# A change to a kernel

A Trainium2 kernel in raw Bass. Each change is traced through the code before it is run; then its result is given, and at the end why.

## The inputs

From the reference program:

~~~python
kernel_name = 'mk_prb_d1_jaxref_r8_3a9162'
~~~

The reference program's inputs, by name, type and shape:

~~~text
L0_attn_x: float32 [8, 512, 128]
L0_attn_norm_w: float32 [128]
L0_attn_in_proj_w: float32 [512, 128]
L0_attn_conv_w: float32 [256, 1, 4]
L0_attn_conv_b: float32 [256]
L0_attn_x_proj_w: float32 [40, 256]
L0_attn_dt_proj_w: float32 [256, 8]
L0_attn_dt_proj_b: float32 [256]
L0_attn_A_log: float32 [256, 16]
L0_attn_D_param: float32 [256]
L0_attn_out_proj_w: float32 [128, 256]
L0_ffn_w_router: float32 [8, 128]
L0_ffn_w_gate: float32 [8, 128, 352]
L0_ffn_w_up: float32 [8, 128, 352]
L0_ffn_w_down: float32 [8, 352, 128]
~~~

## The kernel

This version passes the check below. Parts that the changes do not touch are left out, as marked.

~~~python
import numpy as np
import concourse.bass as bass
from concourse import mybir
from contextlib import ExitStack
FP32 = mybir.dt.float32
BF16 = mybir.dt.bfloat16
ALU = mybir.AluOpType
ACT = mybir.ActivationFunctionType
AX = mybir.AxisListType
def build(nc, x, norm_w, w_in, conv_w, conv_b, x_proj, x_proj_r, dt_proj, dt_b, a_log, d_par, w_out,
          w_router, w_gate, w_up, w_down, ident, rank8, before, steps, pick, x_slots, y_slots, out):
    P = 128
    NB, T, H = 8, 512, 128
    TT = T // P
    NT = NB * TT
    NH = 2
    C = NH * P
    S = 16
    K = conv_w.shape[0]
    R = dt_proj.shape[0]
    E, F = w_gate.shape[0], w_gate.shape[2]
    FC = [(f, min(128, F - f)) for f in range(0, F, 128)]
    NJ = 72
    assert NJ * P >= 2 * NT * P + E * (P - 1) and x_slots.shape[0] == NJ * P
    MB = NJ // (NB - 2)
    KB = 96
    ND = 4
    NG = 4
    LN_EPS = 1e-5
    RMS_EPS = float(np.finfo(np.float32).eps)
    ST_LN, ST_RMS, ST_NORM, ST_TOP, ST_SEL, ST_SLOT, ST_TILE = 7, 15, 20, 33, 34, 55, 59
    ctx = ExitStack()
    with ctx:
        def sb(name, shape, dt=FP32):
            return ctx.enter_context(nc.sbuf_tensor(name, shape, dt))
        def sem(name):
            return ctx.enter_context(nc.semaphore(name))
        id_sb = sb("id_sb", [P, P])
# ... lines 39 to 52 left out
        wg_sb = sb("wg_sb", [P, E, F])
        wu_sb = sb("wu_sb", [P, E, F])
        wd_sb = sb("wd_sb", [P, E, 3, H])
# ... lines 56 to 78 left out
        texp = sb("texp", [1, NJ], mybir.dt.int32)
        acc = x_sb
        xs = [sb(f"xs{i}", [P, H]) for i in range(2)]
        xT = sb("xT", [P, P])
        th = sb("th", [P, F])
        ga = sb("ga", [P, F])
        hid = sb("hid", [P, F])
        hidT = sb("hidT", [P, len(FC), P])
        ys = [sb(f"ys{i}", [P, H]) for i in range(2)]
# ... lines 88 to 91 left out
        b_row = [sb(f"b_row{i}", [KB, T], BF16) for i in range(2)]
        b_rem = sb("b_rem", [KB, T])
        b_mid = sb("b_mid", [KB, T], BF16)
        b_all = sb("b_all", [P, 2, T])
        pick_sb = sb("pick_sb", [KB, S])
        pick_bf = sb("pick_bf", [KB, S, P], BF16)
# ... lines 98 to 120 left out
        bank = [ctx.enter_context(nc.psum_tensor(f"bank{i}", [P, 512], FP32)) for i in range(8)]
        DBU = bank[0:2]
        HT = [bank[2 + q][:, :].rearrange("p (a c) -> p a c", a=2) for q in range(2)]
        YB = bank[2:4]
        FB = bank[4:6]
        GB, UB = bank[6], bank[7]
        TB = (bank[0:2], bank[6:8])
        names = """in_small in_taps in_x0 in_x1 in_x2 in_x3 in_moe fill w_scaled ones xn_c rk_mm scat xs_in0 xs_in1 xt_mm xt_rdy th_rdy ga_rdy hid_rdy hq_mm hq_rdy dn_mm ys_rdy ys_out0 ys_out1 gat0 gat1 gat2 gat3 comb dbuT_a sp_corr a_ready stats_bn st rms_rt xn_w xh_w xn_pe xnT_a xnT_c xh_pe xhT_c
                   lgmm lg_c rt exp_rt rt_p x_pad acc_w g_mm u_mm
                   bb_mm bb_cp dbu_p pick_rdy pick_dve br_mm br_hi br_rem br_mid br_rdy dbu_rdy da_rdy h_rdy ht_rdy y_acc
# ... lines 131 to 133 left out
        BEGIN = {"o_mm": 1, "hid_rdy": 1, "hq_rdy": 1, "dn_mm": 1, "u_mm": 1, "ga_rdy": 1, "hq_mm": 1, "ys_rdy": 1,
                 "ys_out0": 16, "ys_out1": 16, "xh_pe": 2, "xn_pe": 2, "xnT_a": 2, "xhT_c": 2, "lgmm": 2 * TT, "bb_cp": 2, "dbu_p": 4}
        def begin(eng, *mine):
            for name in mine:
                eng.sem_inc(s[name], BEGIN[name])
        def wait(eng, name, val):
            val = val + BEGIN.get(name, 0)
            if isinstance(val, int) and val <= 0:
                return
            eng.wait_ge(s[name], val)
        MOE = [k for k in range(S) if k % 4 != 3]
        assert len(MOE) == MB and MB % 2 == 0
        def tile_of(b, k):
            return (b - 1) * MB + sum(m < k for m in MOE)
        def par_of(k):
            return sum(m < k for m in MOE) % 2
        def half_of(b, k):
            return (b - 1) * (MB // 2) + sum(m < k for m in MOE) // 2
        MSTEPS = (NB - 2) * S
        Z_STEP = {8: 1, 9: 0}
# ... lines 154 to 156 left out
        SMALL = 16 * 16
        NX, XT = 4, NT // 4
        zblk = g_sb[:, 0, 0:P]
        @block.sync
        def _(sp):
# ... lines 162 to 165 left out
            sp.wait_ge(s["in_small"], SMALL)
            sp.wait_ge(s[f"in_x{NX - 1}"], 16)
            sp.dma_start(x_slots.rearrange("(p a) h -> p (a h)", p=P).rearrange("p (r c) -> p r c", c=P),
                         zblk[:, :].unsqueeze(1).to_broadcast([P, NJ, P])).then_inc(s["fill"], 16)
            sp.dma_start(wg_sb[:, :, :], w_gate.rearrange("e h f -> h e f")).then_inc(s["in_moe"], 16)
            sp.dma_start(wu_sb[:, :, :], w_up.rearrange("e h f -> h e f")).then_inc(s["in_moe"], 16)
            for c, (f0, fn) in enumerate(FC):
                sp.dma_start(wd_sb[0:fn, :, c, :], w_down[:, f0:f0 + fn, :].rearrange("e f h -> f e h")).then_inc(s["in_moe"], 16)
            def load(j, q):
                wait(sp, "xt_mm", j - 1)
                sp.dma_start(xs[q][:, :], x_slots[bass.ds(j * P, P), :]).then_inc(s[f"xs_in{q}"], 16)
            def store(j, q):
                wait(sp, "ys_rdy", j + 1)
                sp.dma_start(y_slots[bass.ds(j * P, P), :], ys[q][:, :]).then_inc(s[f"ys_out{q}"], 16)
            sp.wait_ge(s["scat"], 16 * 2 * NT)
            load(0, 0)
            load(1, 1)
            store(0, 0)
            with sp.Fori(1, NJ // 2) as i:
                load(2 * i, 0)
                store(2 * i - 1, 1)
                load(2 * i + 1, 1)
                store(2 * i, 0)
            store(NJ - 1, 1)
            for b in range(NB):
                if b < NB - 1:
                    sp.wait_ge(s["comb"], 2 * TT * (b + 1))
                else:
                    sp.wait_ge(s["o_rdy"], NB)
                sp.dma_start(out_v[:, b * TT:(b + 1) * TT, :], acc[:, b * TT:(b + 1) * TT, :]).then_inc(s["o_out"], 16)
            sp.wait_ge(s["o_out"], 16 * NB)
        def remainder(eng, ops, b):
            eng.wait_ge(s["sp_corr"], b + 1)
            ops.tensor_tensor(sp_m[:, :, :], sp_m[:, :, :], sp_y[:, :, :], ALU.subtract).then_inc(s["sp_rem"], 1)
        def softplus(eng, ops, b, q):
            eng.wait_ge(s["sp_rem"], b + 1)
            eng.wait_ge(s["sp_ln"], b + 1)
            wait(eng, "da_rdy", 2 * S * (b - 1))
            ops.tensor_tensor(delta[q][:, :, :], sp_l[:, :, :], sp_m[:, :, :], ALU.add).then_inc(s["delta_rdy"], 1)
        def input_scale(eng, ops, b, q):
            eng.wait_ge(s["delta_rdy"], b + 1)
            if not isinstance(b, int):
                eng.wait_ge(s["dut_mm"], 2)
            ops.tensor_tensor(du[q][:, :, :], delta[q][:, :, :], u_sb[q][:, :, :], ALU.mult).then_inc(s["du_rdy"], 1)
        @block.scalar
        def _(act):
# ... lines 212 to 224 left out
            def turned(b, q):
                bn, bh = TB[q]
                wait(act, "xn_pe", b + 1)
                wait(act, "lgmm", TT * (b - 1))
                nc.scalar.activation(xnT_st[q], bn[:, :], ACT.Copy).then_inc(s["xnT_a"], 1)
                wait(act, "xh_pe", b + 1)
                nc.scalar.activation(xhT[:, bass.ds(b, 1), K - 1:], bh[:, :], ACT.Copy).then_inc(s["xhT_c"], 1)
            turned(0, 0)
            turned(1, 1)
            act.wait_ge(s["wdt_mm"], 1)
            nc.scalar.activation(wdt_sb[:, :, :].rearrange("p a c -> p (a c)"), bank[3][:, :], ACT.Copy).then_inc(s["wdt_rdy"], 1)
            with act.Fori(1, NB // 2) as j:
                turned(2 * j, 0)
# ... lines 238 to 240 left out
            def decay(b, q, k, halves=(0, 1)):
                n = b * S + k
                for hf in halves:
                    wait(act, "h_rdy", 2 * (n - ND) + hf + 1)
                    if k == 0 and hf == 0:
                        act.wait_ge(s["delta_rdy"], b + 1)
                    nc.scalar.activation(da[k % ND][:, hf, :], delta[q][:, hf, :], ACT.Exp,
                                         scale=a_sb[:, hf, k:k + 1]).then_inc(s["da_rdy"], 1)
            def scaled(b, k):
                q = b % 2
                if b == 0:
                    wait(act, "dbu_rdy", 2 * (k - 1))
                    if k == 0:
                        act.wait_ge(s["dut_rdy"], 2)
                elif k < 4:
                    act.wait_ge(s["h_rdy"], 2 * (b * S + k - 1))
                    act.wait_ge(s["dut_rdy"], 4)
                else:
                    act.wait_ge(s["dbu_rdy"], 2 * (S + k - 3))
                for t in range(TT):
                    last = nc.scalar.activation(dbuT[k % 2][:, t, :], duT[:, t, :], ACT.Copy,
                                                scale=bc_sb[q][:, t, k:k + 1])
                last.then_inc(s["dbuT_a"], 1)
            def input_turned(i):
                for c in range(2):
                    act.wait_ge(s["dut_mm"], 2 * i + c + 1)
                    nc.scalar.activation(duT[:, 2 * c:2 * c + 2, :], FB[1 - c][:, :].rearrange("p (a c) -> p a c", a=2),
                                         ACT.Copy).then_inc(s["dut_rdy"], 1)
            def b_copy(b, k):
                m = (b - 1) * S + k
                act.wait_ge(s["bb_mm"], m + 1)
                wait(act, "dbu_p", 2 * (m - 1))
                nc.scalar.activation(b_all[:, k % 2, :], DBU[k % 2][:, :], ACT.Copy).then_inc(s["bb_cp"], 1)
            def step(b, q, k, more, moe, edge):
                ahead = (b, q, k + 2) if k + 2 < S else (b + 1, 1 - q, k + 2 - S) if more else None
                after_front = k in (4, 6, 7, 8)
                if moe and after_front:
                    experts_in(b, k)
                if not edge:
                    b_copy(ahead[0], ahead[2])
                if ahead:
                    decay(*ahead)
                if moe and not after_front:
                    experts_in(b, k)
                if edge and k == 0 and not more:
                    wait(act, "dbu_p", 2 * (MSTEPS + 2))
                    input_turned(1)
                if edge and k + 1 < S and (more or k > 0):
                    scaled(b, k + 1)
                if k in Z_STEP:
                    z_gate(b, k)
                if moe:
                    experts_out(b, k)
                if more:
                    front(b + 1, 1 - q, k)
            def z_gate(b, k):
                i, hf = k - 8, Z_STEP[k]
                if i == 0:
                    wait(act, "g_rdy", 2 * b)
                act.wait_ge(s["z_mm"], 2 * b + i + 1)
                nc.scalar.activation(zs_sb[:, hf, :], FB[hf][:, :], ACT.Tanh, scale=0.5).then_inc(s["z_th"], 1)
            def experts_in(b, k):
                j, here, prev = tile_of(b, k), k in MOE, k - 1 in MOE
                if prev:
                    wait(act, "hq_mm", j)
                    wait(act, "dn_mm", j - 1)
                    nc.scalar.activation(hidT[:, :, :].rearrange("p c t -> p (c t)"), GB[:, 0:len(FC) * P],
                                         ACT.Copy).then_inc(s["hq_rdy"], 1)
                if here:
                    act.wait_ge(s["xt_mm"], j + 1)
                    wait(act, "u_mm", j)
                    nc.scalar.activation(xT[:, :], UB[:, 0:P], ACT.Copy).then_inc(s["xt_rdy"], 1)
            def experts_out(b, k):
                j, here, prev = tile_of(b, k), k in MOE, k - 1 in MOE
                if prev:
                    q = 1 - par_of(k) if here else par_of(k - 1)
                    wait(act, "dn_mm", j)
                    wait(act, f"ys_out{q}", 16 * half_of(b, k - 1))
                    nc.scalar.activation(ys[q][:, :], UB[:, 0:H], ACT.Copy).then_inc(s["ys_rdy"], 1)
                if here:
                    act.wait_ge(s["g_mm"], j + 1)
                    wait(act, "ga_rdy", j)
                    nc.scalar.activation(th[:, :], GB[:, 0:F], ACT.Tanh, scale=0.5).then_inc(s["th_rdy"], 1)
            def front(b, q, k):
                if k == 3:
                    wait(act, "g_sum", 2 * (b - 1))
                    wait(act, "du_rdy", b - 1)
                    for hf in range(NH):
                        act.wait_ge(s["xc_mm"], 2 * b + hf + 1)
                        nc.scalar.activation(u_sb[q][:, hf, :], FB[hf][:, :], ACT.Silu,
                                             bias=cb_sb[:, hf:hf + 1]).then_inc(s["u_rdy"], 1)
                if k in (5, 6):
                    hf = k - 5
                    if hf == 0:
                        wait(act, "delta_rdy", b)
                    act.wait_ge(s["v_mm"], 2 * b + hf + 1)
                    nc.scalar.activation(sp_m[:, hf, :], FB[hf][:, :], ACT.Relu, bias=dtb_sb[:, hf:hf + 1])
                    nc.scalar.activation(sp_y[:, hf, :], FB[hf][:, :], ACT.Abs,
                                         bias=dtb_sb[:, hf:hf + 1]).then_inc(s["v_out"], 1)
                    act.wait_ge(s["v_out"], 2 * b + hf + 1)
                    nc.scalar.activation(sp_y[:, hf, :], sp_y[:, hf, :], ACT.Exp, scale=-1.0).then_inc(s["sp_exp"], 1)
                if k == 7:
                    act.wait_ge(s["bc_mm"], b + 1)
                    nc.scalar.activation(bc_sb[q][:, :, :], FB[0][:, 0:TT * 2 * S].rearrange("p (t c) -> p t c", t=TT),
                                         ACT.Copy).then_inc(s["bc_rdy"], 1)
                    act.wait_ge(s["sp_w"], b + 1)
                    nc.scalar.activation(sp_l[:, :, :], sp_d[:, :, :], ACT.Ln).then_inc(s["sp_ln"], 1)
                if k == 11:
                    act.wait_ge(s["br_mm"], b)
                    nc.scalar.activation(b_row[q][:, :], FB[0][0:KB, :], ACT.Copy).then_inc(s["br_hi"], 1)
                if k == 13:
                    act.wait_ge(s["br_rem"], b)
                    nc.scalar.activation(b_row[q][32:64, :], b_rem[32:64, :], ACT.Copy)
                    nc.scalar.activation(b_mid[64:96, :], b_rem[64:96, :], ACT.Copy).then_inc(s["br_mid"], 1)
            for k in range(9):
                front(0, 0, k)
# ... lines 357 to 359 left out
            scaled(0, 0)
            for k in range(S):
                step(0, 0, k, True, False, True)
            b_copy(1, 0)
            b_copy(1, 1)
            with act.Fori(0, (NB - 2) // 2) as j:
                for k in range(S):
# ... lines 367 to 372 left out
        def _(pool):
            begin(pool, "dbu_p")
            with nc.allow_non_contiguous_dma(reason="taps over all partitions"):
                pool.dma_start(cw_sb[:, :, :].rearrange("p k c -> p (k c)"),
                               conv_w.rearrange("(a k) c -> a (k c)", a=1).to_broadcast([P, K * C])).then_inc(s["in_taps"], 16)
            nc.gpsimd.memset(xhT[:, :, 0:K - 1], 0.0).then_inc(s["x_pad"], 1)
            nc.gpsimd.memset(xb_sb[:, :, :], 0.0).then_inc(s["pick_rdy"], 1)
            nc.gpsimd.memset(ones_sb[:, :], 1.0).then_inc(s["ones"], 1)
            nc.gpsimd.memset(zero_sb[:, :], 0.0).then_inc(s["ones"], 1)
            nc.gpsimd.memset(zblk, 0.0).then_inc(s["ones"], 1)
            pool.wait_ge(s["in_small"], SMALL)
            pool.wait_ge(s["in_taps"], 16)
# ... lines 385 to 395 left out
            with pool.Fori(0, NB) as b:
                pool.wait_ge(s["xn_w"], b * TT + TT)
                nc.gpsimd.tensor_tensor(acc[:, bass.ds(b * TT, TT), :], x_sb[:, bass.ds(b * TT, TT), :],
                                        xn_all[:, bass.ds(b * TT, TT), :], ALU.add).then_inc(s["acc_w"], 1)
            def scaled(b, q, k):
                m, n = (b - 1) * S + k, b * S + k
                if k == 0:
                    pool.wait_ge(s["du_rdy"], b + 1)
                wait(pool, "bb_cp", m + 1)
                pool.wait_ge(s["h_rdy"], 2 * (n - 1))
                for hf in range(NH):
                    nc.gpsimd.tensor_tensor(dbu[k % 2][:, hf, :], du[q][:, hf, :], b_all[:, k % 2, :],
                                            ALU.mult).then_inc(s["dbu_p"], 1)
            def step(b, q, k, more, back, edge):
                if not edge:
                    if k + 1 < S:
                        scaled(b, q, k + 1)
                    else:
                        scaled(b + 1, 1 - q, 0)
                elif not more and k == 0:
                    scaled(b, q, 1)
                if back and k == 2:
                    gate(b - 1, 1 - q)
                if more:
                    front(b + 1, 1 - q, k)
            def gate(b, q):
                for hf in range(NH):
                    pool.wait_ge(s["g_sum"], 2 * b + hf + 1)
                    if hf == 0:
                        pool.wait_ge(s["z_rdy"], 2 * b + 2)
                    nc.gpsimd.tensor_tensor(g_sb[:, hf, :], g_sb[:, hf, :], zs_sb[:, hf, :], ALU.mult).then_inc(s["g_rdy"], 1)
            def front(b, q, k):
                if k == 9:
                    remainder(pool, nc.gpsimd, b)
                if k == 10:
                    softplus(pool, nc.gpsimd, b, q)
                if k == 11:
                    input_scale(pool, nc.gpsimd, b, q)
            def scatter(n0, n1):
                for n in range(n0, n1):
                    for c in range(2):
                        nc.gpsimd.indirect_dma_start(x_slots, bass.IndirectOffsetOnAxis(ap=slot[:, c, n:n + 1], axis=0),
                                                     xn_all[:, n, :], None).then_inc(s["scat"], 16)
            def gather(n):
                wait(pool, "comb", 2 * (n - NG + 1))
                for c in range(2):
                    nc.gpsimd.indirect_dma_start(yg[:, n % NG, c, :], None, y_slots,
                                                 bass.IndirectOffsetOnAxis(ap=slot[:, c, n:n + 1], axis=0)).then_inc(s[f"gat{n % NG}"], 16)
            pool.wait_ge(s["st"], ST_SLOT)
            pool.wait_ge(s["fill"], 16)
            scatter(0, NT)
            pool.wait_ge(s["dbu_rdy"], 2 * S)
            scaled(1, 1, 0)
            with pool.Fori(0, (NB - 2) // 2) as j:
                for k in range(S):
                    step(2 * j + 1, 1, k, True, True, False)
                for k in range(S):
                    step(2 * j + 2, 0, k, True, True, False)
            wait(pool, "ys_out0", 16 * NJ // 2)
            wait(pool, "ys_out1", 16 * NJ // 2)
            pool.wait_ge(s["sp_rem"], NB)
            for k in range(S):
# ... lines 458 to 462 left out
        def _(dve):
            begin(dve, "hid_rdy", "ga_rdy")
            cnt = [0]
            def st(ins):
                cnt[0] += 1
                ins.then_inc(s["st"], 1)
                dve.wait_ge(s["st"], cnt[0])
# ... lines 470 to 476 left out
            def inverse_root(dst, roots):
                dve.wait_ge(s["rms_rt"], roots)
                st(nc.vector.reciprocal(dst[:, :], root[:, :]))
                st(nc.vector.tensor_tensor(a[:, :], dst[:, :], dst[:, :], ALU.mult))
                st(nc.vector.tensor_tensor(a[:, :], a[:, :], v1[:, :], ALU.mult))
                st(nc.vector.tensor_scalar(a[:, :], a[:, :], -0.5, 1.5, ALU.mult, ALU.add))
                st(nc.vector.tensor_tensor(dst[:, :], dst[:, :], a[:, :], ALU.mult))
# ... lines 484 to 497 left out
            def norm(b, q):
                for t in range(TT):
                    i = b * TT + t
                    nc.vector.tensor_scalar(xn_all[:, bass.ds(i, 1), :], x_sb[:, bass.ds(i, 1), :], mean[:, bass.ds(i, 1)],
                                            rstd[:, bass.ds(i, 1)], ALU.subtract, ALU.mult).then_inc(s["xn_w"], 1)
                wait(dve, "xh_pe", b - 1)
                for t in range(TT):
                    i = b * TT + t
                    dve.wait_ge(s["xn_w"], i + 1)
                    nc.vector.tensor_scalar(xh_st[q][:, t, :], xn_all[:, bass.ds(i, 1), :], rms[:, bass.ds(i, 1)], None,
                                            ALU.mult).then_inc(s["xh_w"], 1)
# ... lines 509 to 511 left out
            dve.wait_ge(s["in_small"], SMALL)
            nc.vector.tensor_copy(pick_bf[:, :, :], pick_sb[:, :].unsqueeze(2).to_broadcast([KB, S, P])).then_inc(s["pick_dve"], 1)
            wait(dve, "lgmm", NT)
            bcast = lambda v: v[:, :].unsqueeze(2).to_broadcast([P, NT, E])
# ... lines 516 to 566 left out
            def scans(b, k):
                n = b * S + k
                first, last = isinstance(b, int) and b == 0, isinstance(b, int) and b == NB - 1
                for hf in range(NH):
                    dve.wait_ge(s["da_rdy"], 2 * n + hf + 1)
                    if first or last and k > 1:
                        dve.wait_ge(s["dbu_rdy"], 2 * (k if first else S + k - 2) + hf + 1)
                        inp = DBU[hf][:, :]
                    else:
                        wait(dve, "dbu_p", 2 * (n - S) + hf + 1)
                        inp = dbu[k % 2][:, hf, :]
                    if hf == 0:
                        wait(dve, "ht_rdy", 2 * (n - 1))
                    nc.vector.tensor_tensor_scan(h_sb[k % 2][:, hf, :], da[k % ND][:, hf, :], inp, 0.0,
                                                 ALU.mult, ALU.add).then_inc(s["h_rdy"], 1)
            def sums(b, q, k):
                n = b * S + k
                for t in range(TT):
                    if t % 2 == 0:
                        dve.wait_ge(s["ht_rdy"], 2 * n + t // 2 + 1)
                    ct = bc_sb[q][:, t, S + k:S + k + 1]
                    if k == 0:
                        if t == 0:
                            wait(dve, "yb_mm", 2 * b)
                        nc.vector.tensor_scalar(y_sb[:, t, :], HT[t // 2][:, t % 2, :], ct, None,
                                                ALU.mult).then_inc(s["y_acc"], 1)
                    else:
                        dve.wait_ge(s["y_acc"], TT * (n - 1) + t + 1)
                        nc.vector.scalar_tensor_tensor(y_sb[:, t, :], HT[t // 2][:, t % 2, :], ct, y_sb[:, t, :],
                                                       ALU.mult, ALU.add).then_inc(s["y_acc"], 1)
            def skip(b, q):
                wait(dve, "o_mm", b)
                for hf in range(NH):
                    dve.wait_ge(s["yb_mm"], 2 * b + hf + 1)
                    nc.vector.scalar_tensor_tensor(g_sb[:, hf, :], u_sb[q][:, hf, :], d_sb[:, hf:hf + 1], YB[hf][:, :],
                                                   ALU.mult, ALU.add).then_inc(s["g_sum"], 1)
            def store(b):
                wait(dve, "o_mm", b + 1)
                a_b = acc[:, bass.ds(b * TT, TT), :]
                nc.vector.tensor_tensor(a_b, GB[:, :].rearrange("p (t c) -> p t c", t=TT), a_b,
                                        ALU.add).then_inc(s["o_rdy"], 1)
            def experts(b, k):
                j = tile_of(b, k)
                dve.wait_ge(s["th_rdy"], j + 1)
                wait(dve, "hid_rdy", j)
                nc.vector.scalar_tensor_tensor(ga[:, :], th[:, :], 1.0, GB[:, 0:F], ALU.add, ALU.mult).then_inc(s["ga_rdy"], 1)
                wait(dve, "ga_rdy", j + 1)
                wait(dve, "u_mm", j + 1)
                wait(dve, "hq_mm", j)
                nc.vector.tensor_tensor(hid[:, :], ga[:, :], UB[:, 0:F], ALU.mult).then_inc(s["hid_rdy"], 1)
            def combine(n):
                dve.wait_ge(s[f"gat{n % NG}"], 32 * (n // NG + 1))
                if n < NT - TT:
                    dve.wait_ge(s["o_rdy"], n // TT + 1)
                for c, p in enumerate((p1, p2)):
                    if c:
                        dve.wait_ge(s["comb"], 2 * n + 1)
                    nc.vector.scalar_tensor_tensor(acc[:, n, :], yg[:, n % NG, c, :], p[:, n:n + 1], acc[:, n, :],
                                                   ALU.mult, ALU.add).then_inc(s["comb"], 1)
            def soft(b):
                dve.wait_ge(s["sp_exp"], 2 * b + 2)
                nc.vector.tensor_scalar(sp_d[:, :, :], sp_y[:, :, :], 1.0, None, ALU.add).then_inc(s["sp_w"], 1)
                dve.wait_ge(s["sp_w"], b + 1)
                nc.vector.scalar_tensor_tensor(sp_y[:, :, :], sp_d[:, :, :], -1.0, sp_y[:, :, :], ALU.add,
                                               ALU.subtract).then_inc(s["sp_corr"], 1)
            def step(b, q, k, more, back, moe):
                scans(b, k)
                if moe and k - 1 in MOE:
                    experts(b, k - 1)
                if back and k == 1:
                    skip(b - 1, 1 - q)
                if back and k == 4:
                    store(b - 1)
                if k > 0:
                    sums(b, q, k - 1)
                elif back:
                    sums(b - 1, 1 - q, S - 1)
                if more and k == 7:
                    soft(b + 1)
                if k in Z_STEP:
                    z_gate(b, k)
                if more and k in (12, 13):
                    b_rest(b + 1, 1 - q, k)
                if isinstance(b, int) and b == 0:
                    if k == 9:
                        remainder(dve, nc.vector, 1)
                    if k == 10:
                        softplus(dve, nc.vector, 1, 1)
                    if k == 11:
                        input_scale(dve, nc.vector, 1, 1)
                if not more and k > 0:
                    combine(2 * k - 2)
                    combine(2 * k - 1)
            def b_rest(b, q, k):
                if k == 12:
                    dve.wait_ge(s["br_hi"], b)
                    nc.vector.tensor_tensor(b_rem[:, :], FB[0][0:KB, :], b_row[q][:, :], ALU.subtract).then_inc(s["br_rem"], 1)
                else:
                    dve.wait_ge(s["br_mid"], b)
                    nc.vector.tensor_tensor(b_row[q][64:96, :], b_rem[64:96, :], b_mid[64:96, :],
                                            ALU.subtract).then_inc(s["br_rdy"], 1)
            def z_gate(b, k):
                i, hf = k - 8, Z_STEP[k]
                dve.wait_ge(s["z_th"], 2 * b + i + 1)
                nc.vector.scalar_tensor_tensor(zs_sb[:, hf, :], zs_sb[:, hf, :], 1.0, FB[hf][:, :], ALU.add,
                                               ALU.mult).then_inc(s["z_rdy"], 1)
# ... lines 673 to 692 left out
        def _(pe):
            begin(pe, "o_mm", "dn_mm", "u_mm", "hq_mm", "xh_pe", "xn_pe", "lgmm")
            MM = nc.tensor.matmul
            pe.wait_ge(s["in_small"], SMALL)
            def turn(b, q):
# ... lines 698 to 711 left out
                for t in range(TT):
                    MM(bank[2][:, bass.ds((b * TT + t) * E, E)], xnT_st[q][:, t * P:(t + 1) * P], wr_sb[:, :],
                       start=True, stop=True).then_inc(s["lgmm"], 1)
            turn(0, 0)
            turn(1, 1)
# ... lines 717 to 721 left out
            def dbu_turn(b, k):
                n = b * S + k
                pe.wait_ge(s["dbuT_a"], k + 1 if b == 0 else S + k - 1)
                if b > 0 and k == 2:
                    wait(pe, "bb_cp", MSTEPS + 2)
                for hf in range(NH):
                    wait(pe, "h_rdy", 2 * (n - 1) + hf + 1)
                    for t in range(TT):
                        last = nc.tensor.transpose(DBU[hf][:, t * P:(t + 1) * P], dbuT[k % 2][:, t, hf * P:(hf + 1) * P], id_sb[:, :])
                    last.then_inc(s["dbu_rdy"], 1)
            def b_spread(b, q, k):
                m = (b - 1) * S + k
                if k == 0:
                    pe.wait_ge(s["br_rdy"], b)
                wait(pe, "bb_cp", m - 1)
                MM(DBU[k % 2][:, :], pick_bf[:, k, :], b_row[q][:, :], start=True, stop=True).then_inc(s["bb_mm"], 1)
            def input_turn(b, q):
                pe.wait_ge(s["du_rdy"], b + 1)
                pe.wait_ge(s["bc_rdy"], b + 1)
                wait(pe, "z_rdy", 2 * b)
                wait(pe, "br_rem", b)
                for i in range(2):
                    for t in (2 * i, 2 * i + 1):
                        for hf in range(NH):
                            last = nc.tensor.transpose(FB[1 - i][:, (t % 2) * C + hf * P:(t % 2) * C + (hf + 1) * P],
                                                       du[q][:, hf, t * P:(t + 1) * P], id_sb[:, :])
                    last.then_inc(s["dut_mm"], 1)
            def h_turn(b, k, parts=(0, 1)):
                n = b * S + k
                pe.wait_ge(s["h_rdy"], 2 * n + 2)
                if k == 0:
                    wait(pe, "g_sum", 2 * b)
                for i in parts:
                    wait(pe, "y_acc", TT * (n - 1) + 2 * i + 2)
                    for t in (2 * i, 2 * i + 1):
                        for hf in range(NH):
                            last = nc.tensor.transpose(HT[i][:, t % 2, hf * P:(hf + 1) * P], h_sb[k % 2][:, hf, t * P:(t + 1) * P], id_sb[:, :])
                    last.then_inc(s["ht_rdy"], 1)
            TAPS = {0: ((0, 0), (0, 1), (0, 2)), 1: ((0, 3), (1, 0)), 2: ((1, 1), (1, 2), (1, 3))}
            def front(b, q, k):
                for hf, tap in TAPS.get(k, ()):
                    if hf == 0 and tap == 0 and (not isinstance(b, int) or b > 0):
                        if isinstance(b, int):
                            pe.wait_ge(s["dut_rdy"], 2)
                        else:
                            pe.wait_ge(s["br_rem"], b - 1)
                    last = MM(FB[hf][:, :], wk_sb[:, tap, hf * P:(hf + 1) * P], xhT[:, bass.ds(b, 1), tap:tap + T],
                              start=(tap == 0), stop=(tap == K - 1))
                    if tap == K - 1:
                        last.then_inc(s["xc_mm"], 1)
                if k in (4, 5):
                    hf = k - 4
                    if hf == 0:
                        pe.wait_ge(s["u_rdy"], 2 * b + 2)
                        pe.wait_ge(s["wdt_rdy"], 1)
                    for c in range(NH):
                        last = MM(FB[hf][:, :], wdt_sb[:, c, hf * P:(hf + 1) * P], u_sb[q][:, c, :], start=(c == 0), stop=(c == 1))
                    last.then_inc(s["v_mm"], 1)
                if k == 7:
                    pe.wait_ge(s["v_out"], 2 * b + 1)
                    for t in range(TT):
                        for hf in range(NH):
                            last = MM(FB[0][:, t * 2 * S:(t + 1) * 2 * S], u_sb[q][:, hf, t * P:(t + 1) * P], xp_sb[:, hf, R:],
                                      start=(hf == 0), stop=(hf == 1))
                    last.then_inc(s["bc_mm"], 1)
                if k == 10:
                    wait(pe, "z_rdy", 2 * b)
                    for hf in range(NH):
                        last = MM(FB[0][0:KB, :], xb_sb[:, hf, :], u_sb[q][:, hf, :], start=(hf == 0), stop=(hf == 1))
                    last.then_inc(s["br_mm"], 1)
            def z_mm(b, k, more):
                hf = Z_STEP[k + 1]
                if more:
                    if hf:
                        pe.wait_ge(s["v_out"], 2 * b + 4)
                    else:
                        pe.wait_ge(s["bc_rdy"], b + 2)
                else:
                    pe.wait_ge(s["dut_rdy"], 4)
                MM(FB[hf][:, :], wz_sb[:, hf * P:(hf + 1) * P], xhT[:, bass.ds(b, 1), K - 1:], start=True,
                   stop=True).then_inc(s["z_mm"], 1)
            def y_turn(b):
                pe.wait_ge(s["y_acc"], TT * S * (b + 1))
                for hf in range(NH):
                    for t in range(TT):
                        last = nc.tensor.transpose(YB[hf][:, t * P:(t + 1) * P], y_sb[:, t, hf * P:(hf + 1) * P], id_sb[:, :])
                    last.then_inc(s["yb_mm"], 1)
            def project(b):
                pe.wait_ge(s["g_rdy"], 2 * b + 2)
                for t in range(TT):
                    for hf in range(NH):
                        last = MM(GB[:, t * H:(t + 1) * H], g_sb[:, hf, t * P:(t + 1) * P], wo_sb[:, hf, :],
                                  start=(hf == 0), stop=(hf == 1))
                last.then_inc(s["o_mm"], 1)
            def hidden_turn(j):
                wait(pe, "hid_rdy", j)
                for c, (f0, fn) in enumerate(FC):
                    last = nc.tensor.transpose(GB[0:fn, c * P:(c + 1) * P], hid[:, f0:f0 + fn], id_sb[:, :])
                last.then_inc(s["hq_mm"], 1)
            def slots_turn(b, k):
                j, q = tile_of(b, k), par_of(k)
                pe.wait_ge(s[f"xs_in{q}"], 16 * (half_of(b, k) + 1))
                wait(pe, "hid_rdy", j)
                if k - 1 not in MOE:
                    wait(pe, "ys_rdy", j)
                nc.tensor.transpose(UB[:, 0:P], xs[q][:, :], id_sb[:, :]).then_inc(s["xt_mm"], 1)
            def expert(j):
                return nc.tensor.value_load(texp[0:1, bass.ds(j, 1)], min_val=0, max_val=E - 1)
            def down(j, e, here):
                wait(pe, "hq_rdy", j)
                if here:
                    pe.wait_ge(s["xt_rdy"], j + 1)
                for c, (f0, fn) in enumerate(FC):
                    last = MM(UB[:, 0:H], hidT[0:fn, c, :], wd_sb[0:fn, bass.ds(e, 1), c, :], start=(c == 0),
                              stop=(c == len(FC) - 1))
                last.then_inc(s["dn_mm"], 1)
            def gate_up(j, e):
                pe.wait_ge(s["xt_rdy"], j + 1)
                wait(pe, "hq_rdy", j)
                MM(GB[:, 0:F], xT[:, :], wg_sb[:, bass.ds(e, 1), :], start=True, stop=True).then_inc(s["g_mm"], 1)
                wait(pe, "ys_rdy", j)
                MM(UB[:, 0:F], xT[:, :], wu_sb[:, bass.ds(e, 1), :], start=True, stop=True).then_inc(s["u_mm"], 1)
            def step(b, q, k, more, back, moe, edge, e_prev):
                here, prev = moe and k in MOE, moe and k - 1 in MOE
                j = tile_of(b, k)
                e_here = expert(j) if here else None
                h_at = (b, k - 1) if k > 0 else (b - 1, S - 1) if back else None
                if back and k == 1:
                    h_at = None
                if not edge:
                    b_spread(b if k + 2 < S else b + 1, q if k + 2 < S else 1 - q, (k + 2) % S)
                elif back and k == 0:
                    input_turn(b, q)
                elif k > 1 or not back:
                    dbu_turn(b, k)
                if back and k == 1:
                    y_turn(b - 1)
                if h_at:
                    h_turn(*h_at, (0,))
                if here:
                    slots_turn(b, k)
                if prev:
                    hidden_turn(j)
                if h_at:
                    h_turn(*h_at, (1,))
                if prev and not here:
                    down(j, e_prev, here)
                if more and k != 4:
                    front(b + 1, 1 - q, k)
                if k + 1 in Z_STEP:
                    z_mm(b, k, more)
                if prev and here:
                    down(j, e_prev, here)
                if back and k == 1:
                    h_turn(b, 0)
                if back and k == 3:
                    project(b - 1)
                if here:
                    if k == 4:
                        pe.wait_ge(s["o_rdy"], b)
                    gate_up(j, e_here)
                if more and k == 4:
                    front(b + 1, 1 - q, k)
                return e_here
            def batch(b, q, more, back, moe, edge):
                e = None
                for k in range(S):
                    e = step(b, q, k, more, back, moe, edge, e)
# ... lines 890 to 892 left out
            for k in range(8):
                front(0, 0, k)
                if k == 5:
                    pe.wait_ge(s["st"], ST_SEL)
                    pe.wait_ge(s["ones"], 1)
                    sel_v = sel[:, :, :].rearrange("p n e -> p (n e)")
                    MM(bank[2][:, 0:NT * E], before_sb[:, :], sel_v, start=True, stop=True).then_inc(s["rk_mm"], 1)
                    MM(bank[2][:, NT * E:2 * NT * E], ones_sb[:, :], sel_v, start=True, stop=True).then_inc(s["rk_mm"], 1)
            input_turn(0, 0)
            pe.wait_ge(s["st"], ST_TILE)
            batch(0, 0, True, False, False, True)
            pe.wait_ge(s["h_rdy"], 2 * S)
            pe.wait_ge(s["pick_dve"], 1)
            b_spread(1, 1, 0)
            b_spread(1, 1, 1)
            pe.wait_ge(s["in_moe"], 16 * (2 + len(FC)))
            with pe.Fori(0, (NB - 2) // 2) as j:
                batch(2 * j + 1, 1, True, True, True, False)
# ... lines 911 to 915 left out
_IN = ["x", "norm_w", "w_in", "conv_w", "conv_b", "x_proj", "x_proj_r", "dt_proj", "dt_b", "a_log", "d_par", "w_out",
       "w_router", "w_gate", "w_up", "w_down", "ident", "rank8", "before", "steps", "pick"]
def kernel(L0_attn_x, L0_attn_norm_w, L0_attn_in_proj_w, L0_attn_conv_w, L0_attn_conv_b, L0_attn_x_proj_w,
# ... lines 919 to 922 left out
    def halves(a):
        a = np.asarray(a)
        return a.reshape(2, 128, -1).transpose(1, 0, 2)
    arrays = {
# ... lines 927 to 943 left out
        "rank8": np.tile(8.0 - np.arange(8, dtype=np.float32), (128, 1)),
        "before": np.triu(np.ones((128, 128), np.float32), 1),
        "steps": np.tile(np.concatenate([128 * np.arange(32), np.arange(72)]).astype(np.float32), (128, 1)),
    }
    arrays["pick"] = np.tile(np.eye(32, 16, dtype=np.float32), (3, 1))
    nc = bacc.Bacc("TRN2", target_bir_lowering=False, num_devices=1)
    sent, args = {}, []
    for name in _IN:
        a = np.ascontiguousarray(arrays[name])
        sent[f"in_{name}"] = a
        args.append(nc.dram_tensor(f"in_{name}", a.shape, mybir.dt.from_np(a.dtype), kind="ExternalInput").ap())
    out = nc.dram_tensor("out", (4096, 128), FP32, kind="ExternalOutput").ap()
    x_slots = nc.dram_tensor("x_slots", (72 * 128, 128), FP32, kind="Internal").ap()
    y_slots = nc.dram_tensor("y_slots", (72 * 128, 128), FP32, kind="Internal").ap()
    build(nc, *args, x_slots, y_slots, out)
    r = run_bass_kernel_spmd(nc, [sent], core_ids=[0])
    return r.results[0]["out"].reshape(8, 512, 128)
~~~

## The check

Each version is built for the chip and then run in the instruction-level simulator with its race detector on. The run must end, and the outputs must be finite and agree with the reference within bounds. A version can fail by a data race, a semaphore race, a deadlock, NaN or inf, wrong values, a read of memory that it has not written, or a refusal by the build. The simulator fills memory that was never written with NaN and refuses most reads of bytes that still belong to an earlier tile.

## Change 1, to the kernel above

~~~diff
--- before.py
+++ after.py
@@ -21,7 +21,7 @@
     E, F = w_gate.shape[0], w_gate.shape[2]
     FC = [(f, min(128, F - f)) for f in range(0, F, 128)]
     NJ = 72
-    assert NJ * P >= 2 * NT * P + E * (P - 1) and x_slots.shape[0] == NJ * P
+    assert NJ * P >= 2 * NT * P + E * (P - 1) and x_slots.shape[0] == (NJ + 1) * P
     MB = NJ // (NB - 2)
     KB = 96
     ND = 4
@@ -79,7 +79,7 @@
         texp = sb("texp", [1, NJ], mybir.dt.int32)
         acc = x_sb
         xs = [sb(f"xs{i}", [P, H]) for i in range(2)]
-        xT = sb("xT", [P, P])
+        xT = [sb(f"xT{i}", [P, P]) for i in range(2)]
         th = sb("th", [P, F])
         ga = sb("ga", [P, F])
         hid = sb("hid", [P, F])
@@ -124,6 +124,8 @@
         YB = bank[2:4]
         FB = bank[4:6]
         GB, UB = bank[6], bank[7]
+        XB = bank[1]
+        XO = len(FC) * P
         TB = (bank[0:2], bank[6:8])
         names = """in_small in_taps in_x0 in_x1 in_x2 in_x3 in_moe fill w_scaled ones xn_c rk_mm scat xs_in0 xs_in1 xt_mm xt_rdy th_rdy ga_rdy hid_rdy hq_mm hq_rdy dn_mm ys_rdy ys_out0 ys_out1 gat0 gat1 gat2 gat3 comb dbuT_a sp_corr a_ready stats_bn st rms_rt xn_w xh_w xn_pe xnT_a xnT_c xh_pe xhT_c
                    lgmm lg_c rt exp_rt rt_p x_pad acc_w g_mm u_mm
@@ -166,7 +168,7 @@
             sp.wait_ge(s["in_small"], SMALL)
             sp.wait_ge(s[f"in_x{NX - 1}"], 16)
             sp.dma_start(x_slots.rearrange("(p a) h -> p (a h)", p=P).rearrange("p (r c) -> p r c", c=P),
-                         zblk[:, :].unsqueeze(1).to_broadcast([P, NJ, P])).then_inc(s["fill"], 16)
+                         zblk[:, :].unsqueeze(1).to_broadcast([P, NJ + 1, P])).then_inc(s["fill"], 16)
             sp.dma_start(wg_sb[:, :, :], w_gate.rearrange("e h f -> h e f")).then_inc(s["in_moe"], 16)
             sp.dma_start(wu_sb[:, :, :], w_up.rearrange("e h f -> h e f")).then_inc(s["in_moe"], 16)
             for c, (f0, fn) in enumerate(FC):
@@ -180,12 +182,13 @@
             sp.wait_ge(s["scat"], 16 * 2 * NT)
             load(0, 0)
             load(1, 1)
-            store(0, 0)
             with sp.Fori(1, NJ // 2) as i:
                 load(2 * i, 0)
+                store(2 * i - 2, 0)
+                load(2 * i + 1, 1)
                 store(2 * i - 1, 1)
-                load(2 * i + 1, 1)
-                store(2 * i, 0)
+            load(NJ, 0)
+            store(NJ - 2, 0)
             store(NJ - 1, 1)
             for b in range(NB):
                 if b < NB - 1:
@@ -270,18 +273,15 @@
                 m = (b - 1) * S + k
                 act.wait_ge(s["bb_mm"], m + 1)
                 wait(act, "dbu_p", 2 * (m - 1))
-                nc.scalar.activation(b_all[:, k % 2, :], DBU[k % 2][:, :], ACT.Copy).then_inc(s["bb_cp"], 1)
+                nc.scalar.activation(b_all[:, k % 2, :], DBU[0][:, :], ACT.Copy).then_inc(s["bb_cp"], 1)
             def step(b, q, k, more, moe, edge):
                 ahead = (b, q, k + 2) if k + 2 < S else (b + 1, 1 - q, k + 2 - S) if more else None
-                after_front = k in (4, 6, 7, 8)
-                if moe and after_front:
-                    experts_in(b, k)
                 if not edge:
                     b_copy(ahead[0], ahead[2])
+                if moe and k in MOE:
+                    slots_out(b, k)
                 if ahead:
                     decay(*ahead)
-                if moe and not after_front:
-                    experts_in(b, k)
                 if edge and k == 0 and not more:
                     wait(act, "dbu_p", 2 * (MSTEPS + 2))
                     input_turned(1)
@@ -299,28 +299,25 @@
                     wait(act, "g_rdy", 2 * b)
                 act.wait_ge(s["z_mm"], 2 * b + i + 1)
                 nc.scalar.activation(zs_sb[:, hf, :], FB[hf][:, :], ACT.Tanh, scale=0.5).then_inc(s["z_th"], 1)
-            def experts_in(b, k):
-                j, here, prev = tile_of(b, k), k in MOE, k - 1 in MOE
-                if prev:
-                    wait(act, "hq_mm", j)
-                    wait(act, "dn_mm", j - 1)
-                    nc.scalar.activation(hidT[:, :, :].rearrange("p c t -> p (c t)"), GB[:, 0:len(FC) * P],
-                                         ACT.Copy).then_inc(s["hq_rdy"], 1)
-                if here:
-                    act.wait_ge(s["xt_mm"], j + 1)
-                    wait(act, "u_mm", j)
-                    nc.scalar.activation(xT[:, :], UB[:, 0:P], ACT.Copy).then_inc(s["xt_rdy"], 1)
+            def slots_out(b, k):
+                j, q = tile_of(b, k) + 1, 1 - par_of(k)
+                act.wait_ge(s["xt_mm"], j + 1)
+                nc.scalar.activation(xT[q][:, :], XB[:, XO:XO + P], ACT.Copy).then_inc(s["xt_rdy"], 1)
             def experts_out(b, k):
                 j, here, prev = tile_of(b, k), k in MOE, k - 1 in MOE
-                if prev:
-                    q = 1 - par_of(k) if here else par_of(k - 1)
-                    wait(act, "dn_mm", j)
-                    wait(act, f"ys_out{q}", 16 * half_of(b, k - 1))
-                    nc.scalar.activation(ys[q][:, :], UB[:, 0:H], ACT.Copy).then_inc(s["ys_rdy"], 1)
                 if here:
                     act.wait_ge(s["g_mm"], j + 1)
                     wait(act, "ga_rdy", j)
                     nc.scalar.activation(th[:, :], GB[:, 0:F], ACT.Tanh, scale=0.5).then_inc(s["th_rdy"], 1)
+                if prev:
+                    wait(act, "hq_mm", j)
+                    wait(act, "dn_mm", j - 1)
+                    nc.scalar.activation(hidT[:, :, :].rearrange("p c t -> p (c t)"), XB[:, 0:len(FC) * P],
+                                         ACT.Copy).then_inc(s["hq_rdy"], 1)
+                    q = par_of(k - 1)
+                    wait(act, "dn_mm", j)
+                    wait(act, f"ys_out{q}", 16 * half_of(b, k - 1))
+                    nc.scalar.activation(ys[q][:, :], XB[:, 0:H], ACT.Copy).then_inc(s["ys_rdy"], 1)
             def front(b, q, k):
                 if k == 3:
                     wait(act, "g_sum", 2 * (b - 1))
@@ -360,6 +357,8 @@
             scaled(0, 0)
             for k in range(S):
                 step(0, 0, k, True, False, True)
+            act.wait_ge(s["xt_mm"], 1)
+            nc.scalar.activation(xT[0][:, :], XB[:, XO:XO + P], ACT.Copy).then_inc(s["xt_rdy"], 1)
             b_copy(1, 0)
             b_copy(1, 1)
             with act.Fori(0, (NB - 2) // 2) as j:
@@ -631,8 +630,6 @@
                                                ALU.subtract).then_inc(s["sp_corr"], 1)
             def step(b, q, k, more, back, moe):
                 scans(b, k)
-                if moe and k - 1 in MOE:
-                    experts(b, k - 1)
                 if back and k == 1:
                     skip(b - 1, 1 - q)
                 if back and k == 4:
@@ -641,6 +638,8 @@
                     sums(b, q, k - 1)
                 elif back:
                     sums(b - 1, 1 - q, S - 1)
+                if moe and k in MOE:
+                    experts(b, k)
                 if more and k == 7:
                     soft(b + 1)
                 if k in Z_STEP:
@@ -723,6 +722,7 @@
                 n = b * S + k
                 pe.wait_ge(s["dbuT_a"], k + 1 if b == 0 else S + k - 1)
                 if b > 0 and k == 2:
+                    wait(pe, "ys_rdy", NJ)
                     wait(pe, "bb_cp", MSTEPS + 2)
                 for hf in range(NH):
                     wait(pe, "h_rdy", 2 * (n - 1) + hf + 1)
@@ -733,8 +733,8 @@
                 m = (b - 1) * S + k
                 if k == 0:
                     pe.wait_ge(s["br_rdy"], b)
-                wait(pe, "bb_cp", m - 1)
-                MM(DBU[k % 2][:, :], pick_bf[:, k, :], b_row[q][:, :], start=True, stop=True).then_inc(s["bb_mm"], 1)
+                wait(pe, "bb_cp", m)
+                MM(DBU[0][:, :], pick_bf[:, k, :], b_row[q][:, :], start=True, stop=True).then_inc(s["bb_mm"], 1)
             def input_turn(b, q):
                 pe.wait_ge(s["du_rdy"], b + 1)
                 pe.wait_ge(s["bc_rdy"], b + 1)
@@ -816,31 +816,26 @@
             def hidden_turn(j):
                 wait(pe, "hid_rdy", j)
                 for c, (f0, fn) in enumerate(FC):
-                    last = nc.tensor.transpose(GB[0:fn, c * P:(c + 1) * P], hid[:, f0:f0 + fn], id_sb[:, :])
+                    last = nc.tensor.transpose(XB[0:fn, c * P:(c + 1) * P], hid[:, f0:f0 + fn], id_sb[:, :])
                 last.then_inc(s["hq_mm"], 1)
-            def slots_turn(b, k):
-                j, q = tile_of(b, k), par_of(k)
-                pe.wait_ge(s[f"xs_in{q}"], 16 * (half_of(b, k) + 1))
-                wait(pe, "hid_rdy", j)
-                if k - 1 not in MOE:
-                    wait(pe, "ys_rdy", j)
-                nc.tensor.transpose(UB[:, 0:P], xs[q][:, :], id_sb[:, :]).then_inc(s["xt_mm"], 1)
+            def slots_turn(j, q, half):
+                pe.wait_ge(s[f"xs_in{q}"], 16 * (half + 1))
+                nc.tensor.transpose(XB[:, XO:XO + P], xs[q][:, :], id_sb[:, :]).then_inc(s["xt_mm"], 1)
             def expert(j):
                 return nc.tensor.value_load(texp[0:1, bass.ds(j, 1)], min_val=0, max_val=E - 1)
-            def down(j, e, here):
+            def down(j, e):
                 wait(pe, "hq_rdy", j)
-                if here:
-                    pe.wait_ge(s["xt_rdy"], j + 1)
                 for c, (f0, fn) in enumerate(FC):
-                    last = MM(UB[:, 0:H], hidT[0:fn, c, :], wd_sb[0:fn, bass.ds(e, 1), c, :], start=(c == 0),
+                    last = MM(XB[:, 0:H], hidT[0:fn, c, :], wd_sb[0:fn, bass.ds(e, 1), c, :], start=(c == 0),
                               stop=(c == len(FC) - 1))
                 last.then_inc(s["dn_mm"], 1)
-            def gate_up(j, e):
+            def gate(j, q, e):
                 pe.wait_ge(s["xt_rdy"], j + 1)
-                wait(pe, "hq_rdy", j)
-                MM(GB[:, 0:F], xT[:, :], wg_sb[:, bass.ds(e, 1), :], start=True, stop=True).then_inc(s["g_mm"], 1)
-                wait(pe, "ys_rdy", j)
-                MM(UB[:, 0:F], xT[:, :], wu_sb[:, bass.ds(e, 1), :], start=True, stop=True).then_inc(s["u_mm"], 1)
+                wait(pe, "ga_rdy", j)
+                MM(GB[:, 0:F], xT[q][:, :], wg_sb[:, bass.ds(e, 1), :], start=True, stop=True).then_inc(s["g_mm"], 1)
+            def up(j, q, e):
+                wait(pe, "hid_rdy", j)
+                MM(UB[:, 0:F], xT[q][:, :], wu_sb[:, bass.ds(e, 1), :], start=True, stop=True).then_inc(s["u_mm"], 1)
             def step(b, q, k, more, back, moe, edge, e_prev):
                 here, prev = moe and k in MOE, moe and k - 1 in MOE
                 j = tile_of(b, k)
@@ -859,27 +854,35 @@
                 if h_at:
                     h_turn(*h_at, (0,))
                 if here:
-                    slots_turn(b, k)
-                if prev:
-                    hidden_turn(j)
+                    wait(pe, "ys_rdy", j - 1 if prev else j)
+                    pe.wait_ge(s["xt_rdy"], j + 1)
+                    slots_turn(j + 1, 1 - par_of(k), half_of(b, k) + par_of(k))
                 if h_at:
                     h_turn(*h_at, (1,))
+                if here:
+                    if k == 4:
+                        pe.wait_ge(s["o_rdy"], b)
+                    gate(j, par_of(k), e_here)
+                if prev:
+                    if here:
+                        pe.wait_ge(s["xt_rdy"], j + 2)
+                    else:
+                        wait(pe, "ys_rdy", j - 1)
+                    hidden_turn(j)
+                if here:
+                    up(j, par_of(k), e_here)
+                if back and k == 1:
+                    h_turn(b, 0)
                 if prev and not here:
-                    down(j, e_prev, here)
+                    down(j, e_prev)
                 if more and k != 4:
                     front(b + 1, 1 - q, k)
                 if k + 1 in Z_STEP:
                     z_mm(b, k, more)
-                if prev and here:
-                    down(j, e_prev, here)
-                if back and k == 1:
-                    h_turn(b, 0)
                 if back and k == 3:
                     project(b - 1)
-                if here:
-                    if k == 4:
-                        pe.wait_ge(s["o_rdy"], b)
-                    gate_up(j, e_here)
+                if prev and here:
+                    down(j, e_prev)
                 if more and k == 4:
                     front(b + 1, 1 - q, k)
                 return e_here
@@ -903,6 +906,7 @@
             batch(0, 0, True, False, False, True)
             pe.wait_ge(s["h_rdy"], 2 * S)
             pe.wait_ge(s["pick_dve"], 1)
+            slots_turn(0, 0, 0)
             b_spread(1, 1, 0)
             b_spread(1, 1, 1)
             pe.wait_ge(s["in_moe"], 16 * (2 + len(FC)))
@@ -953,7 +957,7 @@
         sent[f"in_{name}"] = a
         args.append(nc.dram_tensor(f"in_{name}", a.shape, mybir.dt.from_np(a.dtype), kind="ExternalInput").ap())
     out = nc.dram_tensor("out", (4096, 128), FP32, kind="ExternalOutput").ap()
-    x_slots = nc.dram_tensor("x_slots", (72 * 128, 128), FP32, kind="Internal").ap()
+    x_slots = nc.dram_tensor("x_slots", (73 * 128, 128), FP32, kind="Internal").ap()
     y_slots = nc.dram_tensor("y_slots", (72 * 128, 128), FP32, kind="Internal").ap()
     build(nc, *args, x_slots, y_slots, out)
     r = run_bass_kernel_spmd(nc, [sent], core_ids=[0])
~~~

### Trace

1. Hunks in order.
- Assert: `x_slots` now has (NJ+1)·P rows.
- `xT` becomes two buffers.
- New `XB = bank[1]`, `XO = len(FC)*P`.
- Fill DMA broadcasts NJ+1 blocks.
- SP loads and stores are reordered, and `load(NJ, 0)` is added.
- `b_copy` reads DBU[0] only.
- ACT: `slots_out` is added. `experts_out` does th, then hidT, then ys, both of the latter from XB. There is a prologue copy into xT[0].
- DVE: `experts` moves to its own step, after `sums`.
- PE: `dbu_turn` gains a `ys_rdy` wait. `b_spread` uses bank 0 and waits for one more copy. hidden, slots and down target XB. gate and up are split. The step is reordered, with a prologue `slots_turn(0,0,0)`.
- `x_slots` is (73*128, 128).

2. Shapes. `wd_sb` has 3 chunks, so with three entries in FC, XO=384 and XO+P=512. XB's slot region is columns 384:512 and its hidden region 0:384, all in one 2 KiB bank. `x_slots` gives 73 rows per partition under `(p a) h`, so r=73 matches `[P, NJ + 1, P]`. `load(72)` reads rows 9216 to 9343, which are inside the tensor and zeroed by the fill. The fill is waited by Pool before the scatter, and `scat` is waited by SP before any load.

3. SP order. For i=1: load 2, store 0, load 3, store 1. For i=35: load 70, store 68, load 71, store 69. Then load 72, store 70, store 71. All 72 stores and 73 loads appear once. `load(j)` waits `xt_mm >= j-1`, so tile j-2 has left xs[q]; j=72 waits 71, covering tile 70. Can a store block a needed load? `store(2i-2)` waits for ys of tile 2i-2, made in the step of tile 2i-1. That step's `slots_turn` needs load(2i), already issued. `load(2i+1)` is needed only in the step of tile 2i. `store(2i-1)` waits for ys made in the step of tile 2i, or in the gap step before it, after load(2i+1). No cycle. ys reuse of tile j needs store j-2, which always precedes in SP's order.

4. Slot indices. MB=12 is even, so par_of(k)=j%2. For tile j+1, q=1-par and half=j//2+j%2=(j+1)//2. j=0: q 1, half 0. j=1: q 0, half 1, waiting xs_in0>=32, met by load 2. j=71: q 0, half 36, waiting 592=16·37, and there are 37 even loads. This matches.

5. xT WAR: the old `wait(act, "u_mm", j)` is gone. `slots_out` at tile j writes xT[(j+1)%2], last read by gate and up of tile j-1. It waits `xt_mm >= j+2`, and PE issues that transpose after up(j-1). The Trainium skill's TensorE page states that MATMULs complete in program order, so the increment implies the reads are done. gate(j) waits `xt_rdy >= j+1`; the prologue supplies 1.

6. Bank 1 between PE and ACT, prev and here, for example b=1 k=1 j=1. `wait(pe, "ys_rdy", j - 1)` is 1 with the begin value, and `xt_rdy>=2`. The transpose of tile 2 writes XB and ACT copies it. PE writes banks 3 and 6, then waits `xt_rdy >= j + 2` = 3 before `hidden_turn`. ACT copies hidT after hq_mm>=2. down waits hq_rdy>=2, then writes XB 0:128. ACT reads ys after dn_mm>=2. At k=2, j=2, PE waits ys_rdy>=2 before the next transpose. Each PE write follows the previous ACT read.

7. Gap steps. k=3, j=3: not here, and PE waits ys_rdy 2+1=3, so tile 1's ys is out. Tile 3's xT copy was waited at k=2 (`xt_rdy>=4`). k=4, j=3: not prev, waits ys_rdy>=4, so tile 2's ys is out. At k=5, `xt_rdy>=5` covers the copy made at k=4. The last tile: k=14, j=71 waits xt_rdy>=73; k=15 waits ys_rdy>=72. Closed by those waits.

8. Accumulation flags in XB: does a transpose clear the bits of an open group? down's three matmuls are consecutive on PE, and no other XB write falls between them. Its first uses start=True. hidT reads all partitions even if the last chunk is short; bank 1 was written earlier in full by `dbu_turn`.

9. Entry to and exit from bank 1. Batch 0's scans read DBU[1]; PE waits `h_rdy, 2 * S` before `slots_turn(0,0,0)`. ACT's matching wait comes after its batch 0 steps, and the load depends only on fill and scatter, neither of which waits on this PE point. On exit, `dbu_turn(7,2)` waits ys_rdy>=73, all 72 tiles; the last xT read was covered at k=14. DVE reads DBU again only from k=2 of batch 7.

10. Bank 0. b_spread m waits bb_cp>=m+2, that is m copies after the begin of 2. b_copy m waits bb_mm>=m+1. m=1 in the prologue waits for b_copy(1,0), which follows ACT's xT[0] copy, and PE issued that transpose earlier. Last m=97, 98 copies, and `MSTEPS + 2` plus 2 = 100 agrees.

11. GB and UB. gate(j) waits ga_rdy>=j+1, so tile j-1's ga, itself after th, has read GB. project(b-1) at k=3 follows `hidden_turn`, which waits hid of the k=2 tile, and hid follows ga. gate at k=4 waits `o_rdy >= b`, which DVE's store(b-1) gives at step 4 before `experts(b,4)`. up(j) waits hid_rdy>=j+1, so UB has been read.

12. Could the DVE move deadlock? experts(b,k) sits after sums(k-1), which needs h_turn(k-1) of PE step k; both parts precede gate. It needs th (ACT step k after g_mm), u_mm of tile j, and hq_mm>=j+1, from hidden_turn of tile j-1 before up(j). That hidden_turn needs hid from DVE step k-1, or from step k-2 after a gap step. ACT's th precedes its hidT wait, so ga is not held up. No cycle.

13. Step k=1: h_turn(b,0) now runs before front. It waits g_sum 2b from skip(b-1), which follows y_turn in the same PE step and scans(b,1). The scan needs ht of (b-1,15), issued at PE step 0. DVE step 0's experts needs only PE step 0's gate and up. It closes.

14. Later handshakes. PE step 7 z_mm waits v_out from ACT step 6, whose ys copy needs PE step 6's down. PE step 8 z_mm waits bc_rdy from ACT step 7, which needs the front matmul of PE step 7. PE step 14's b_spread waits br_rdy from DVE step 13, which needs ACT front 13, after PE step 13's down. All point backwards.

15. Space: xT adds 512 bytes per partition. The total cannot be formed, because several allocations are left out.

16. Every traced wait orders its access. The riskiest new access is ACT's reads of bank 1 beside three kinds of PE writes, closed by `pe.wait_ge(s["xt_rdy"], j + 2)` and the `ys_rdy` waits. The remaining risk is the unseen space total and the omitted lines. The forecast is a pass.

Verdict before the run: it passes the check (chance of passing: 87 in 100).

### Result

The version passed the check.

## Why change 1 passed

A near version failed with a data race:

~~~text
PsumBankConflict: PSUM bank conflict (core 0): PE WRITE(bank1) and the earlier Activation READ(bank1) both use PSUM bank 1, partitions 0-31, and nothing orders them: the earlier instruction is Activation instruction #169 and engine PE is only synchronized with Activation instructions through #168.
Prior Instruction I-463 : ACT Activation wait:S[xt_mm]>=R[Activation_tmp_460] out=[dt.float32@xT1_set:[[128, 128], [1, 128]]] in=[dt.float32@bank1_set+384:[[512, 128], [1, 128]], 0, 1, 0] func=ActivationFunctionType.Copy  update:S[xt_rdy]++1
[cut]
~~~

From that version to this one:

~~~diff
--- before.py
+++ after.py
@@ -856,4 +856,5 @@
                 if here:
                     wait(pe, "ys_rdy", j - 1 if prev else j)
+                    pe.wait_ge(s["xt_rdy"], j + 1)
                     slots_turn(j + 1, 1 - par_of(k), half_of(b, k) + par_of(k))
                 if h_at:
~~~

The tightest place is a step with `here` and `prev` whose predecessor was `here` but not `prev`: k = 1, 5, 9, 13. At k=0 of batch 1, PE transposes tile 1 into `XB[:, XO:XO + P]` and ACT copies it to `xT[1]`. Step 0 is not `prev`, so `pe.wait_ge(s["xt_rdy"], j + 2)` is skipped, and `gate(0)` waits only for 1. At k=1 PE writes tile 2 over the same columns. `wait(pe, "ys_rdy", j - 1 if prev else j)` then asks for 1, which `begin` alone supplies. Only `pe.wait_ge(s["xt_rdy"], j + 1)`, here 2, orders the write after the copy.

The near version lacks that line. Its message shows ACT reading `bank1_set+384` into `xT1_set`, with PE synchronized one Activation instruction short. That fits k=0: PE's `wait(pe, "bb_cp", m)` at k=1 reaches the `b_copy` that ACT issues just before `slots_out`. The PE write is not printed, so `slots_turn` at k=1 is likely, not named.

The deciding rule, two engines on one PSUM bank need an order, comes from the message. The Trainium skill's PSUM page also says such a collision raises an error and corrupts reads. The near version on a chip: not run.

The trace in hindsight. The forecast was right. Steps 6 and 7 decided it: `xt_rdy>=2` at k=1 and "At k=5, xt_rdy>=5 covers the copy made at k=4".

Step 16 is false in "closed by `pe.wait_ge(s["xt_rdy"], j + 2)` and the `ys_rdy` waits": at k = 1, 5, 9, 13 neither covers the last slot copy; the `j + 1` wait does.

Step 6 is false for its k=1 example in "PE writes banks 3 and 6": `h_at = None` there, so only bank 6 is written between.

Step 3 is false in "made in the step of tile 2i-1": tile 2's ys is made in gap step k=3, and tile 8's in k=11. The conclusion stands.

Step 12 is false for k=1 in "both parts precede gate": there `h_turn(b, 0)` runs after `gate`, `hidden_turn` and `up`. Those three need `hid` and `ga` of tile j-1, from DVE step 0, and ACT's `xt_rdy` copies, none of which waits for DVE step 1, so no cycle forms and the conclusion stands.

The pass settles the space total of step 15 and the left-out lines for the simulator.

To carry over. When a PSUM region is refilled one tile ahead, check the copy of the first refill after each gap in the schedule: a wait issued only in `prev` steps leaves that copy unordered against the next refill unless another wait, here the next refill's own, covers it.
